# A change to a kernel

A Trainium2 kernel in raw Bass. Each change is traced through the code before it is run; then its result is given, and at the end why.

## The inputs

From the reference program:

~~~python
kernel_name = 'mk_flamingo_gated_d4_seqx_r8_6b99dd'
~~~

The reference program's inputs, by name, type and shape:

~~~text
x: float32 [8, 256, 128]
ctx_1024: float32 [8, 512, 128]
itok_BxS_8_8191: int32 [8, 256]
itok_BxS2_1_8191: int32 [8, 512]
mask_BxSxS2_if1: int32 [8, 256, 512]
mask_SxS2_bk0: bool [256, 512]
mask_BxS2_bk1: bool [8, 512]
g_xattn: float32 [4]
g_ffn: float32 [4]
L0_xattn_Wq: float32 [128, 128]
L0_xattn_bq: float32 [128]
L0_xattn_Wk: float32 [128, 128]
L0_xattn_bk: float32 [128]
L0_xattn_Wv: float32 [128, 128]
L0_xattn_bv: float32 [128]
L0_xattn_Wo: float32 [128, 128]
L0_xattn_bo: float32 [128]
L0_ffn_Wg: float32 [128, 8]
L0_ffn_W1: float32 [8, 128, 512]
L0_ffn_b1: float32 [8, 512]
L0_ffn_W2: float32 [8, 512, 128]
L0_ffn_b2: float32 [8, 128]
L1_xattn_w_query: float32 [128, 16, 64]
L1_xattn_b_query: float32 [16, 1, 64]
L1_xattn_w_value: float32 [128, 16, 64]
L1_xattn_b_value: float32 [16, 1, 64]
L1_xattn_w_key: float32 [128, 16, 64]
L1_xattn_b_key: float32 [16, 1, 64]
L1_xattn_w_projection: float32 [16, 128, 64]
L1_xattn_b_projection: float32 [1, 128]
L1_ffn_rhs: float32 [128, 128]
L2_xattn_W_q: float32 [128, 128]
L2_xattn_W_k: float32 [128, 128]
L2_xattn_W_v: float32 [128, 128]
L2_xattn_W_o: float32 [128, 128]
L2_ffn_router_W: float32 [128, 15]
L2_ffn_router_b: float32 [15]
L2_ffn_sW1: float32 [128, 128]
L2_ffn_sb1: float32 [128]
L2_ffn_sW2: float32 [128, 128]
L2_ffn_sb2: float32 [128]
L2_ffn_eW1: float32 [15, 128, 128]
L2_ffn_eb1: float32 [15, 128]
L2_ffn_eW2: float32 [15, 128, 128]
L2_ffn_eb2: float32 [15, 128]
L3_xattn_Wq: float32 [128, 128]
L3_xattn_bq: float32 [128]
L3_xattn_Wk: float32 [128, 128]
L3_xattn_bk: float32 [128]
L3_xattn_Wv: float32 [128, 128]
L3_xattn_bv: float32 [128]
L3_xattn_Wo: float32 [128, 128]
L3_xattn_bo: float32 [128]
L3_ffn_weight: float32 [128, 128]
L3_ffn_bias: float32 [128]
~~~

## The kernel

This version passes the check below. Parts that the changes do not touch are left out, as marked.

~~~python
from contextlib import ExitStack
import numpy as np
import concourse.bass as bass
from concourse import mybir
P = 128
B, S, S2, D = 8, 256, 512, 128
NTILE = B * S // P
QT = S // P
KT = S2 // P
CHUNK = 512
NCHUNK = B * S // CHUNK
HEADS = 16
# ... lines 13 to 31 left out
    def sb(self, name, shape, dt=F32):
        return self.stack.enter_context(self.nc.sbuf_tensor(f"{self.name}_{name}", shape, dt))
    def ps(self, name, shape, dt=F32):
        return self.stack.enter_context(self.nc.psum_tensor(f"{self.name}_{name}", shape, dt))
    def sem(self, name):
        handle = self.nc.alloc_semaphore(f"{self.name}_{name}")
        Phase.used.append(handle)
        return handle
# ... lines 40 to 50 left out
def load_phase(nc, io, res):
    with Phase(nc, "load") as ph:
        loaded, gates_in, gates_done = ph.sem("loaded"), ph.sem("gates_in"), ph.sem("gates_done")
        ones_done, cast_done = ph.sem("ones_done"), ph.sem("cast_done")
        raw_gates = ph.sb("raw_gates", [P, 8])
        res.qkv_in, res.ctx_in = ph.sem("qkv_in"), [ph.sem(f"ctx_in{i}") for i in range(CTX_LOADS)]
# ... lines 57 to 105 left out
    for _ in range(n):
# ... lines 107 to 115 left out
def norm_phase(nc, io, res, name, transposed=True, router=None):
# ... lines 117 to 197 left out
def layer0_attention(nc, io, res):
    scale = 1.0 / float(np.sqrt(L0_E))
# ... lines 200 to 204 left out
def attend_layer0(nc, io, res, outer, O, scale):
# ... lines 206 to 210 left out
    rows = L0_GROUPS * L0_HEADS
# ... lines 212 to 214 left out
    with Phase(nc, "a0a") as ph:
        first = ph.sb("first", [P, NTILE, 6 * rows])
# ... lines 217 to 248 left out
        res.stores = [(s, 96) for s in k_stored] + [(s, 16) for s in wk_stored + wv_stored]
# ... lines 250 to 263 left out
        with ph.block() as block:
            @block.gpsimd
            def _(pool):
# ... lines 267 to 269 left out
                def subtract(t, b):
# ... lines 271 to 273 left out
                def weighted(t, b):
# ... lines 275 to 318 left out
            def _(pe):
# ... lines 320 to 343 left out
                def bias(out, at, n):
# ... lines 345 to 514 left out
def project_out(nc, io, res, ph, O, wo_name, bo_name, gate, constants):
    wo = ph.sb("wo", [P, D])
# ... lines 517 to 592 left out
    def __init__(self, ph, io, res, E, top_k, w_name, b_name, constants=None):
        self.constants = constants
        self.io, self.res, self.E, self.top_k, self.w_name, self.b_name = io, res, E, top_k, w_name, b_name
# ... lines 596 to 605 left out
        self.w_in, self.logits, self.biased, self.topped, self.shifted, self.exped, self.summed, self.inverted, self.normed = (
            ph.sem(n) for n in ("router_in", "logits", "biased", "topped", "shifted", "exped", "summed", "inverted", "normed"))
# ... lines 608 to 657 left out
class LateValues:
    def __init__(self, ph, res, chunks, banks=None):
        self.res, self.chunks = res, chunks
# ... lines 661 to 681 left out
    def finish(self, sp):
# ... lines 683 to 708 left out
    first, pair, inv = ph.sb("first", [P, E]), ph.sb("pair", [P, NTILE]), ph.sb("inv", [P, NTILE])
# ... lines 710 to 829 left out
def queued_experts(nc, io, res, xn_dram, y_dram, weight, token, target):
# ... lines 831 to 834 left out
    with Phase(nc, "f0e") as ph:
# ... lines 836 to 853 left out
        weighted, added, zeroed, stats_done, aggr_done = ph.sem("weighted"), ph.sem("added"), ph.sem("zeroed"), ph.sem("stats_done"), ph.sem("aggr_done")
        with ph.block() as block:
            @block.sync
            def _(sp):
# ... lines 858 to 871 left out
                for c in range(NCHUNK):
                    rows = y_dram[2 * c * CHUNK:2 * (c + 1) * CHUNK]
# ... lines 874 to 964 left out
class SharedRouter(Router):
# ... lines 966 to 968 left out
        self.mask = ph.sb("mask", [P, NTILE, 15])
# ... lines 970 to 973 left out
    def vector(self, dve):
        super().vector(dve)
        mask, onehot, step = self.mask, self.onehot, self.step
# ... lines 977 to 1000 left out
def layer2_experts(nc, io, res):
    E = L2_EXPERTS
    LEAD, H_RING, B2_TURN = 3, 3, 6
    with Phase(nc, "f2") as outer:
# ... lines 1005 to 1007 left out
        with Phase(nc, "f2e") as ph:
# ... lines 1009 to 1018 left out
            with ph.block() as block:
                @block.tensor
                def _(pe):
                    def hide(e, c):
# ... lines 1023 to 1027 left out
                        pe.matmul(psH[n % H_RING][:], w1[:, e, :], res.xnT[:, c * CHUNK:(c + 1) * CHUNK], start=True, stop=True).then_inc(hidden, 1)
# ... lines 1029 to 1064 left out
                def _(act):
                    def hide(e):
                        if e == 0:
                            act.wait_ge(weights_in[0], 64)
                        for c in range(NCHUNK):
# ... lines 1070 to 1073 left out
                            act.activation(hT[e % (LEAD + 1)][:, c * CHUNK:(c + 1) * CHUNK], psH[n % H_RING][:], ACT.Relu, bias=b1[:, e:e + 1]).then_inc(acted, 1)
# ... lines 1075 to 1106 left out
HEAD_E = D // HEADS
PAIRS = HEADS // 2
COMBOS = ((0, 0), (0, 1), (0, 2), (1, 0), (1, 1), (2, 0))
HEAD_ROWS = len(COMBOS) * HEAD_E
GROUP_ROWS = 64
RUNS = ((0, 3), (3, 5), (5, 6))
N_COPIES = 6
RING = 3
V_COLS = 32
SLOT = HEAD_E + 1
QUAD = 4
QUADS = HEADS // QUAD
HALF = HEADS // 2
class LayerTwo:
    name, weights, keys, q_bias = "a2", "L2", 0, False
    scale = 1.0 / float(np.sqrt(HEAD_E))
    gate, sink, slopes = 2, 1.0, True
class LayerThree:
    name, weights, keys, q_bias = "a3", "L3", 1, True
    scale = float(D) ** -0.5
    gate, sink, slopes = 3, 0.0, False
def max_place(h, t):
    return (h // HALF * HALF + h % 2 * (HALF // 2) + h % HALF // 2) * QT + t
class NarrowBuffers:
    def __init__(self, nc, ph):
        self.k_op = [ph.sb(f"k_op{i}", [P, PAIRS, S2], BF16) for i in range(RING)]
        self.q_op = [ph.sb(f"q_op{i}", [P, PAIRS, S], BF16) for i in range(RING)]
        self.values = [ph.sb(f"values{i}", [P, KT, HEADS, V_COLS]) for i in range(RING)]
        self.wq, self.wv, self.wo = ([ph.sb(f"{n}{i}", [P, D]) for i in range(2)] for n in ("wq", "wv", "wo"))
        self.bq, self.bv, self.bo = ph.sb("bq", [P, 1]), ph.sb("bv", [P, 1]), ph.sb("bo", [1, D])
        self.pos_scr = nc.dram_tensor("pos_parts", [B, 3, S2], BF16).ap()
    def load_keys(self, sp, ks, u, r, sem):
        one = bass.ds(u, 1)
        for j in range(2):
            for first, end in RUNS:
                rows_j = slice(j * GROUP_ROWS + first * HEAD_E, j * GROUP_ROWS + end * HEAD_E)
                sp.dma_start(self.k_op[r][rows_j].rearrange("p t k -> p (t k)"),
                             ks[one, j, 0:end - first].rearrange("o c e t k -> (o c e) (t k)")).then_inc(sem, 16)
    def load_positions(self, sp, u, r, sem):
        for j, a in ((j, a) for j in range(2) for a in range(3)):
            at = j * GROUP_ROWS + HEAD_ROWS + 3 * a
            sp.dma_start(self.k_op[r][at:at + 3], self.pos_scr[bass.ds(u, 1)].rearrange("o c k -> (o c) k").unsqueeze(1).to_broadcast([3, PAIRS, S2])).then_inc(sem, 16)
# ... lines 1149 to 1151 left out
class NarrowConstants:
# ... lines 1153 to 1161 left out
    def sync(self, sp, io):
# ... lines 1163 to 1174 left out
        for r in range(RING):
            for j in range(2):
                at = j * GROUP_ROWS + HEAD_ROWS
                sp.dma_start(nb.q_op[r][at:at + 9], self.slopes_b[:, j * PAIRS:(j + 1) * PAIRS, :]).then_inc(self.placed, 16)
# ... lines 1179 to 1187 left out
    def vector(self, dve):
        p0, p1, p2 = (self.pos_parts[:, k, :] for k in range(3))
        cut = self.pos_cut
# ... lines 1191 to 1193 left out
        dve.tensor_copy(p0, self.posf[:]).then_inc(cut, 1)
        dve.wait_ge(cut, 2)
        dve.tensor_tensor(self.posr[:], self.posf[:], p0, ALU.subtract).then_inc(cut, 1)
# ... lines 1197 to 1199 left out
        dve.tensor_tensor(p2, self.posr[:], p1, ALU.subtract).then_inc(cut, 1)
# ... lines 1201 to 1239 left out
        pool.tensor_copy(nb.pad[:], self.pad_i[:]).then_inc(self.mask_done, 1)
        pool.wait_ge(self.mask_done, RING + 4)
def narrow_attention(nc, io, res, cfg):
    rows = HEAD_ROWS + (9 if cfg.slopes else 0)
    with Phase(nc, cfg.name) as ph:
# ... lines 1245 to 1252 stand in the diff
        madd = [ph.sb(f"madd{i}", [P, QT, S2], BF16) for i in range(RING)]
        maddT = [ph.sb(f"maddT{i}", [P, KT, S], BF16) for i in range(RING)]
        mx = [ph.sb(f"mx{i}", [P, HEADS * QT]) for i in range(RING)]
        max_rest = ph.sb("max_rest", [HALF * QT, P])
        max_parts = [ph.sb(f"max_parts{i}", [HALF * QT, 3, P], BF16) for i in range(2)]
        probs = ph.sb("probs", [P, 2 * QUAD, KT, S])
        OT = ph.sb("OT", [P, 2, S])
        den, rec = ph.sb("den", [P, 4, 4, 2]), ph.sb("rec", [P, 4, 4, 2])
        A = ph.sb("A", [P, QT, D])
        AT = ph.sb("AT", [P, S])
        junk = [ph.sb(f"junk{i}", [P, S2], BF16) for i in range(2)]
        carrier = [ph.sb(f"carrier{i}", [P, 1]) for i in range(2)]
        if cfg.slopes:
            mask_i = [ph.sb(f"mask{i}", [P, QT, S2], I32) for i in range(RING)]
# ... lines 1267 to 1270 left out
        psM = [ph.ps(f"psM{i}", [P, S2]) for i in range(2)]
        psE = [ph.ps(f"psE{i}", [P, 2, 2, S]) for i in range(2)]
        psO = ph.ps("psO", [P, 2, S])
        psX = ph.ps("psX", [P, CHUNK])
        stats_done, aggr_done = ph.sem("stats_done"), ph.sem("aggr_done")
        n_keys = 2 * len(RUNS) + 6 * cfg.slopes
        n_loads = n_keys + 2 * N_COPIES + 1
        biased, split = ph.sem("biased"), ph.sem("split")
        query_made, bias_scaled, bias_made, row_done = (ph.sem(n) for n in ("query_made", "bias_scaled", "bias_made", "row_done"))
        mask_in = [ph.sem(f"mask_in{i}") for i in range(RING)]
        loaded = [ph.sem(f"loaded{i}") for i in range(RING)]
        masked, half_masked = ph.sem("masked"), ph.sem("half_masked")
        max_scored, max_read = ph.sem("max_scored"), ph.sem("max_read")
        max_turned, max_split = ph.sem("max_turned"), ph.sem("max_split")
        max_in = [ph.sem(f"max_in{i}") for i in range(2)]
        v_made, v_out = ph.sem("v_made"), ph.sem("v_out")
        scored, exped, weighted = ph.sem("scored"), ph.sem("exped"), ph.sem("weighted")
# ... lines 1288 to 1296 stand in the diff
            if eng is nc.tensor:
                for v in range(2, B):
                    step(v, v % RING, v // RING, inner=True)
            else:
                with eng.Fori(0, (B - 2) // RING) as i:
# ... lines 1302 to 1307 stand in the diff
                def load_masks(u, r):
                    if cfg.slopes:
                        one = bass.ds(u, 1)
                        sp.dma_start(mask_i[r][:], io["mask"][one].rearrange("o (t p) k -> p (o t) k", p=P)).then_inc(mask_in[r], 16)
                        sp.dma_start(maskT_i[r][:], io["maskT"][one].rearrange("o (t p) q -> p (o t) q", p=P)).then_inc(mask_in[r], 16)
                def load_keys(u, r):
                    if u > 0:
                        nb.load_keys(sp, ks, u, r, loaded[r])
                        if cfg.slopes:
# ... lines 1317 to 1340 stand in the diff
                maxima(0, 0, 0)
                maxima(0, 0, 1)
                for v in range(2, B):
                    r = v % RING
                    sp.wait_ge(exped, (v - 2) * HEADS + 1)
                    load_masks(v, r)
                    load_keys(v, r)
                    load_queries(v, r)
# ... lines 1349 to 1353 left out
            def _(pool):
                def masks(u, r, turn, first):
                    if cfg.slopes:
                        pool.wait_ge(mask_in[r], 32 * (turn + 1))
                    if not first:
                        pool.wait_ge(exped, (u - RING + 1) * HEADS)
                    if cfg.slopes:
                        pool.tensor_scalar(madd[r][:], mask_i[r][:], 0.0, -BIG, ALU.is_equal, ALU.mult).then_inc(masked, 1)
                        pool.tensor_scalar(maddT[r][:], maskT_i[r][:], 0.0, -BIG, ALU.is_equal, ALU.mult).then_inc(masked, 1)
                    else:
                        pool.tensor_copy(padT_now[r][:], padT[:, bass.ds(u, 1), :].rearrange("p o k -> p (o k)")).then_inc(pad_taken, 1)
                        pool.tensor_tensor(madd[r][:], tri[:], pad[:, bass.ds(u, 1), :].to_broadcast([P, QT, S2]), ALU.mult).then_inc(pad_mixed, 1)
                        pool.wait_ge(pad_mixed, u + 1)
                        pool.tensor_scalar(madd[r][:], madd[r][:], BIG, None, ALU.subtract).then_inc(masked, 1)
                        pool.wait_ge(pad_taken, u + 1)
                        for t in range(KT):
                            last = pool.tensor_scalar(maddT[r][:, t, :], triT[:, t, :], padT_now[r][:, t:t + 1], BIG, ALU.mult, ALU.subtract)
# ... lines 1371 to 1381 stand in the diff
                    if n >= 2:
                        pe.wait_ge(biased, n - 1)
                    pe.matmul(psM[n % 2][:], wq[:], res.xnT[:, n * CHUNK:(n + 1) * CHUNK], start=True, stop=True).then_inc(query_made, 1)
# ... lines 1385 to 1390 stand in the diff
                        for g in range(2):
                            n = t * 2 + g
                            last = pe.transpose(psX[:, n * P:(n + 1) * P], OT[:, g, t * P:(t + 1) * P], res.ident[:])
                    last.then_inc(out_turned, 1)
                def turn_back(u):
                    pe.wait_ge(normed, 2 * u + 2)
                    for t in range(QT):
                        last = pe.transpose(psX[:, t * P:(t + 1) * P], A[:, t, :], res.ident[:])
                    last.then_inc(back_turned, 1)
                def project(u):
# ... lines 1401 to 1411 stand in the diff
                    if not (first and n < 2):
                        pe.wait_ge(max_read, v * HEADS * QT + n - 1)
                    group = slice(j * GROUP_ROWS, j * GROUP_ROWS + rows)
# ... lines 1415 to 1420 stand in the diff
                    if s % HALF == 0:
                        pe.wait_ge(max_in[s // HALF], 96 * (w + 1))
                    if not (first and s < 2):
                        pe.wait_ge(exped, w * HEADS + s - 1)
                    for k in range(2):
                        at = (s % 2 * 2 + k) * P
                        for j in range(2):
                            group = slice(j * GROUP_ROWS, j * GROUP_ROWS + rows + 3)
                            pe.matmul(psE[s % 2][:, j, k, :], k_op[r][group, s // 2, at:at + P], q_op[r][group, s // 2, :],
                                      start=(k == 0), stop=False, skip_group_check=True)
                def mask(r, s, j, row_group, last):
                    group = slice(row_group * GROUP_ROWS, (row_group + 1) * GROUP_ROWS)
                    return pe.matmul(psE[s % 2][:, j, :, :], res.identb[group, :], maddT[r][group, s % 2 * 2:s % 2 * 2 + 2, :],
                                     start=False, stop=last, skip_group_check=True)
                def weigh(w, r, quad, t, first):
                    if t == 0:
                        pe.wait_ge(exped, w * HEADS + (quad + 1) * QUAD)
                        if quad == 0 and not first:
                            pe.wait_ge(out_read, w)
                    g, s = quad // 2, quad % 2
                    for j in range(QUAD):
                        h = quad * QUAD + j
                        last = pe.matmul(psO[32 * j:32 * j + 32, g, :], values[r][:, t, h, :], probs[:, h % (2 * QUAD), t, :],
                                         start=(s == 0 and t == 0), stop=(s == 1 and t == KT - 1),
                                         tile_position=(0, 32 * j), skip_group_check=True)
# ... lines 1446 to 1479 stand in the diff
                                turn_out(v - 2)
                            if s == BACK_SLOT:
                                turn_back(v - 2)
                            if s == PROJECT_SLOT:
                                project(v - 2)
                        if take_max:
                            if s == MAX_SLOTS[0]:
                                if finish:
                                    pe.wait_ge(added, v - 1)
                                elif v >= 1:
                                    pe.wait_ge(max_split, 2 * n_split * v)
                                turn_maxima(v, r, 0)
                            if s == V_SLOT:
                                pe.wait_ge(max_split, 2 * n_split * v + n_split)
                                for t in range(KT):
                                    last = pe.matmul(psX[:, t * P:(t + 1) * P], cT[r][:, t * P:(t + 1) * P], wv[:], start=True, stop=True)
                                last.then_inc(v_made, 1)
                steps(pe, step)
                for t in range(KT):
                    weigh(B - 1, (B - 1) % RING, QUADS - 1, t, False)
                pe.wait_ge(added, B - 1)
                turn_out(B - 1)
                turn_back(B - 1)
                project(B - 1)
            @block.scalar
            def _(act):
                if cfg.q_bias:
# ... lines 1507 to 1515 stand in the diff
                def copy_back(u):
                    act.wait_ge(back_turned, u + 1)
                    act.copy(AT[:], psX[:, 0:S]).then_inc(back_copied, 1)
                def copy_values(v, r):
                    act.wait_ge(v_made, v + 1)
                    for s in range(2):
# ... lines 1522 to 1536 stand in the diff
                            if s == BACK_SLOT:
                                copy_back(v - 2)
                        if take_max and s == V_SLOT:
                            copy_values(v, r)
                steps(act, step)
                read_out(B - 1)
                copy_back(B - 1)
            @block.vector
            def _(dve):
                if cfg.q_bias:
                    dve.tensor_scalar(bqs[:], nb.bq[:], cfg.scale, None, ALU.mult).then_inc(bias_scaled, 1)
# ... lines 1548 to 1556 stand in the diff
                    dve.tensor_tensor(p2, y_rest[:], p1, ALU.subtract).then_inc(split, 1)
                if cfg.q_bias:
                    dve.wait_ge(bias_made, 1)
                    dve.tensor_tensor(bias_row[:], psX[0:1, 0:D], nb.bo[:], ALU.add).then_inc(row_done, 1)
                def normalise(u):
                    dve.wait_ge(out_turned, u + 1)
                    turned = psX[:].rearrange("p (n j m) -> p n j m", n=4, j=4)
                    dve.tensor_scalar(den[:], turned[:, :, :, HEAD_E:2 * SLOT:SLOT], cfg.sink, None, ALU.add).then_inc(den_done, 1)
                    dve.wait_ge(den_done, u + 1)
                    dve.reciprocal(rec[:], den[:]).then_inc(rec_done, 1)
                    dve.wait_ge(rec_done, u + 1)
                    for s in range(2):
                        dve.tensor_tensor(A[:].rearrange("p t (g s j c) -> p (t g) s j c", g=2, s=2, j=4)[:, :, s],
                                          turned[:, :, :, s * SLOT:s * SLOT + HEAD_E],
# ... lines 1571 to 1576 stand in the diff
                    t = s % 2
                    for j in range(2):
                        h = s // 2 * 2 + j
                        dve.wait_ge(max_scored, v * HEADS * QT + QT * s + j + 1)
                        dve.memset(carrier[j][:], 0.0)
                        dve.tensor_tensor_reduce(junk[j][:], psM[j][:], madd[r][:, t, :], 1.0, -3.0e38, ALU.add, ALU.max,
                                                 mx[r][:, max_place(h, t):max_place(h, t) + 1]).then_inc(max_read, 1)
                def split_max(v, half):
                    done = (2 * v + half) * n_split
                    dve.wait_ge(max_turned, 2 * v + half + 1)
                    m, parts = psX[0:HALF * QT, 0:P], max_parts[half]
                    dve.tensor_scalar(parts[:, 0, :], m, -1.0, None, ALU.mult).then_inc(max_split, 1)
                    dve.wait_ge(max_split, done + 1)
                    dve.scalar_tensor_tensor(max_rest[:], m, -1.0, parts[:, 0, :], ALU.mult, ALU.subtract).then_inc(max_split, 1)
                    dve.wait_ge(max_split, done + 2)
                    dve.tensor_copy(parts[:, 1, :], max_rest[:]).then_inc(max_split, 1)
                    dve.wait_ge(max_split, done + 3)
                    dve.tensor_tensor(parts[:, 2, :], max_rest[:], parts[:, 1, :], ALU.subtract).then_inc(max_split, 1)
                def step(v, r, turn, inner=False):
# ... lines 1596 to 1602 stand in the diff
                            tile_stats(dve, res, u * QT, QT, u * QT, stats_done, aggr_done)
                        if take_max:
                            maximum(v, r, s)
                        if take_exp and s == MAX_SLOTS[1]:
                            if inner or v >= 2:
                                dve.wait_ge(max_in[1], 96 * (v - 1))
                            split_max(v - 1, 1)
                        if finish:
                            if s == OUT_SLOT:
                                normalise(v - 2)
                            if s == PROJECT_SLOT:
                                add(v - 2)
                        if take_max and s == MAX_SLOTS[0]:
                            if inner or v >= 1:
                                dve.wait_ge(max_in[0], 96 * v)
                            split_max(v, 0)
                steps(dve, step)
                normalise(B - 1)
                add(B - 1)
                dve.wait_ge(added, B)
                tile_stats(dve, res, (B - 1) * QT, QT, (B - 1) * QT, stats_done, aggr_done)
                dve.wait_ge(aggr_done, NTILE)
WIDE_E = 64
WIDE_V = HEADS * WIDE_E
W_PAIRS = HEADS // 2
VC = WIDE_V // CHUNK
def layer1_attention(nc, io, res):
    scale = 1.0 / float(np.sqrt(WIDE_E))
# ... lines 1631 to 1633 left out
    with Phase(nc, "a1") as ph:
        wq, q_bias, wo, bias_row = res.wq1, res.q_bias, res.wo1, res.bias_row1
# ... lines 1636 to 1644 left out
        probs = [ph.sb(f"probs{i}", [P, 2, KT, S]) for i in range(2)]
# ... lines 1646 to 1649 left out
        psM = [ph.ps(f"psM{i}", [P, S2]) for i in range(2)]
        psE = [ph.ps(f"psE{i}", [P, 2, 2, S]) for i in range(halves)]
        psO = ph.ps("psO", [P, 2, S])
        psX = ph.ps("psX", [P, CHUNK])
# ... lines 1654 to 1659 left out
        max_in = [ph.sem(f"max_in{i}") for i in range(2)]
        scored, exped, weighted, o_read = ph.sem("scored"), ph.sem("exped"), ph.sem("weighted"), ph.sem("o_read")
# ... lines 1662 to 1665 left out
        TURN_SLOTS, PROJECT_SLOT = (5, 1), 2
# ... lines 1667 to 1677 left out
        def load(eng, dst, src, b, sem):
            rows = src[bass.ds(b, 1)].rearrange("o p a k -> (o p) (a k)")
            eng.dma_start(dst[:].rearrange("p a k -> p (a k)"), rows).then_inc(sem, 16)
# ... lines 1681 to 1683 left out
        def place(p, j, t):
            half, p = p // (W_PAIRS // 2), p % (W_PAIRS // 2)
            return half * HALF * QT + (j * W_PAIRS // 2 + p) * QT + t
        with ph.block() as block:
            @block.sync
            def _(sp):
                def maxima(b, r, half):
                    sp.wait_ge(max_cast, 2 * b + half + 1)
                    n, pairs = HALF, slice(half * W_PAIRS // 2, (half + 1) * W_PAIRS // 2)
                    for j in range(2):
                        row = max_row[r][j * WIDE_E:j * WIDE_E + 1, pairs, :].rearrange("o a (t q) -> o (a t) q", q=P)
                        sp.dma_start(row, max_b[half][j * n:(j + 1) * n, :]).then_inc(max_in[half], 16)
# ... lines 1696 to 1723 left out
            def _(pool):
# ... lines 1725 to 1729 left out
                def pairs(w, r, first):
                    for p in range(W_PAIRS):
# ... lines 1732 to 1738 left out
                        pool.wait_ge(exped, (n + 1) * halves)
                        pool.tensor_tensor(half_sum[:], probs[p % 2][:, :, 0:2, :], probs[p % 2][:, :, 2:4, :], ALU.add).then_inc(halved, 1)
                        if not (first and p < 2):
                            pool.wait_ge(weighted, 2 * (n - 1))
# ... lines 1743 to 1752 left out
            def _(pe):
                def query(v, p):
                    pe.matmul(psQ, wq[:, p * P:(p + 1) * P], res.xnT[:, bass.ds(v * S, S)], start=True, stop=True).then_inc(q_made, 1)
                def maximum(v, r, p, t, first):
                    g = 2 * p + t
                    pe.wait_ge(q_cast, v * W_PAIRS + p + 1)
                    pe.wait_ge(part_cast, v * W_PAIRS + p + 1)
                    if not first:
                        pe.wait_ge(max_read, 2 * (v * groups + g))
                    elif g >= M_SETS:
                        pe.wait_ge(max_read, 2 * (g - M_SETS + 1))
                    for j in range(2):
                        group = slice(j * WIDE_E, (j + 1) * WIDE_E)
                        pe.matmul(max_bank(g, j, first), qb[r][group, p, t * P:(t + 1) * P], kb[p % K_RING][group, :], start=True, stop=True).then_inc(max_scored, 1)
                def turn_maxima(v, r, half):
                    pe.wait_ge(max_read, 2 * (v * groups + (half + 1) * W_PAIRS))
                    pe.transpose(psT, mx[r][:, half * HALF * QT:(half + 1) * HALF * QT], res.ident[:]).then_inc(max_turned, 1)
                def score(w, r, p, half, first):
                    if p % (W_PAIRS // 2) == 0 and half == 0:
                        pe.wait_ge(max_in[p // (W_PAIRS // 2)], 32 * (w + 1))
                    if not (first and p == 0):
                        pe.wait_ge(exped, (w * W_PAIRS + p - 1) * halves + half + 1)
                    elif half == 0:
                        pe.wait_ge(max_read, 2 * (groups - 1))
                    for k in range(2):
                        at = (2 * half + k) * P
                        for j in range(2):
                            group = slice(j * WIDE_E, (j + 1) * WIDE_E)
                            pe.matmul(psE[half][:, j, k, :], kT[r][group, p, at:at + P], qT[r][group, p, :],
                                      start=(k == 0), stop=False, skip_group_check=True)
                    for j in range(2):
                        group = slice(j * WIDE_E, (j + 1) * WIDE_E)
                        pe.matmul(psE[half][:, j], res.onesb[group, :], max_row[r][group, p, :].unsqueeze(1).to_broadcast([WIDE_E, 2, S]),
                                  start=False, stop=True, skip_group_check=True).then_inc(scored, 1)
                def weigh(w, r, p, first):
                    n = w * W_PAIRS + p
                    pe.wait_ge(exped, (n + 1) * halves)
                    if not (first and p == 0):
                        pe.wait_ge(o_read, n)
                    for k in range(KT):
                        for j in range(2):
                            at = p * P + j * WIDE_E
                            pe.matmul(psO[j * WIDE_E:(j + 1) * WIDE_E, 0, :], values[r][:, k, at:at + WIDE_E], probs[p % 2][:, j, k, :],
                                      start=(k == 0), stop=False, tile_position=(0, j * WIDE_E), skip_group_check=True)
                    pe.wait_ge(summed, n + 1)
                    for j in range(2):
                        pe.matmul(psO[j * WIDE_E:(j + 1) * WIDE_E, 1, :], res.ones[:, 0:WIDE_E], key_sum[p % 2][:, j, :],
                                  start=False, stop=True, tile_position=(0, j * WIDE_E), skip_group_check=True).then_inc(weighted, 1)
# ... lines 1801 to 1808 left out
                def step(v, r, turn, inner=False):
                    take_max, take_exp, finish = inner or v < B, inner or v >= 1, inner or v >= 2
                    first, before = not inner and v <= 1, 1 - r
# ... lines 1812 to 1815 left out
                    for p in range(W_PAIRS):
                        if p == 0 and take_exp:
                            maximum(v - 1, before, W_PAIRS - 1, 1, not inner and v == 1)
                            pe.wait_ge(k_in[before], 16 * (turn + 1 - before))
# ... lines 1820 to 1858 left out
            def _(act):
# ... lines 1860 to 1874 left out
                def step(v, r, turn, inner=False):
                    take_max, take_exp, finish = inner or v < B, inner or v >= 1, inner or v >= 2
                    first, before = not inner and v <= 1, 1 - r
# ... lines 1878 to 1901 left out
            def _(dve):
# ... lines 1903 to 1915 left out
                def maximum(v, r, p, t, first=False):
                    n = v * groups + 2 * p + t
                    dve.wait_ge(max_scored, 2 * n + 2)
                    for j in range(2):
                        at = place(p, j, t)
                        dve.tensor_reduce(mx[r][:, at:at + 1], max_bank(2 * p + t, j, first), AX.X, ALU.max).then_inc(max_read, 1)
                def step(v, r, turn, inner=False):
                    take_max, take_exp, finish = inner or v < B, inner or v >= 1, inner or v >= 2
                    first, before = not inner and v <= 1, 1 - r
# ... lines 1925 to 2057 left out
def layer3_ternary(nc, io, res):
    with Phase(nc, "q3") as ph:
# ... lines 2060 to 2065 left out
        bias = ph.sb("bias", [P, D])
# ... lines 2067 to 2145 left out
def more_layouts(a, io):
    split = lambda w: w.reshape(w.shape[0], D // L0_E, L0_E).transpose(0, 2, 1)
# ... lines 2148 to 2176 left out
    for part in range(3):
# ... lines 2178 to 2186 left out
def build(nc, io):
    res = Resident()
    with Phase(nc, "res") as ph:
        res.X = ph.sb("X", [P, NTILE, D])
        res.xn = ph.sb("xn", [P, NTILE, D])
        res.xnT = ph.sb("xnT", [P, NTILE * P])
        res.stats, res.mv = ph.sb("stats", [P, NTILE, 6]), ph.sb("mv", [P, NTILE, 2])
        res.gates = ph.sb("gates", [P, 8])
        res.ident = ph.sb("ident", [P, P])
        res.identb = ph.sb("identb", [P, P], BF16)
        res.ones = ph.sb("ones", [P, P])
        res.onesb = ph.sb("onesb", [P, P], BF16)
        with Phase(nc, "ahead") as pa:
            res.wq1 = pa.sb("wq1", [P, WIDE_V])
            res.q_bias = pa.sb("q_bias", [P, W_PAIRS])
            res.wo1 = pa.sb("wo1", [P, W_PAIRS, D])
            res.bias_row1 = pa.sb("bias_row1", [1, D])
            res.keys = [nc.dram_tensor(f"keys{i}", [B, 2, 3, HEAD_E, PAIRS, S2], BF16).ap() for i in (2, 3)]
# ... lines 2205 to 2207 left out
            res.y_dram = nc.dram_tensor("f0_y", [2 * NTILE * P + L0_EXPERTS * L0_CAPACITY, D], F32).ap()
# ... lines 2209 to 2269 left out
~~~

## The check

Each version is built for the chip and then run in the instruction-level simulator with its race detector on. The run must end, and the outputs must be finite and agree with the reference within bounds. A version can fail by a data race, a semaphore race, a deadlock, NaN or inf, wrong values, a read of memory that it has not written, or a refusal by the build. The simulator fills memory that was never written with NaN and refuses most reads of bytes that still belong to an earlier tile.

## Change 1, to the kernel above

~~~diff
--- before.py
+++ after.py
@@ -1245,8 +1245,9 @@
         ks = res.keys[cfg.keys]
         nb = res.narrow
         k_op, q_op, values, wq, wv, wo = nb.k_op, nb.q_op, nb.values, nb.wq[cfg.keys], nb.wv[cfg.keys], nb.wo[cfg.keys]
-        bias_row, bqs = ph.sb("bias_row", [1, D]), ph.sb("bqs", [P, 1])
-        y = [ph.sb(f"y{i}", [P, CHUNK]) for i in range(2)]
+        bias_row, bqs, bias_tile = ph.sb("bias_row", [1, D]), ph.sb("bqs", [P, 1]), ph.sb("bias_tile", [P, D])
+        bias_spread, bias_tiled, bias_added = ph.sem("bias_spread"), ph.sem("bias_tiled"), ph.sem("bias_added")
+        y = [ph.sb(f"y{i}", [P, CHUNK]) for i in range(NCHUNK)]
         y_rest = ph.sb("y_rest", [P, CHUNK])
         y_parts = [ph.sb(f"y_parts{i}", [P, 3, CHUNK], BF16) for i in range(NCHUNK)]
         cT = [ph.sb(f"cT{i}", [P, S2]) for i in range(RING)]
@@ -1288,9 +1289,18 @@
         out_read, out_turned, den_done, rec_done, normed = (ph.sem(n) for n in ("out_read", "out_turned", "den_done", "rec_done", "normed"))
         back_turned, back_copied, projected, added = (ph.sem(n) for n in ("back_turned", "back_copied", "projected", "added"))
         pad_taken, pad_mixed = ph.sem("pad_taken"), ph.sem("pad_mixed")
-        MAX_SLOTS, READ_SLOT, OUT_SLOT, BACK_SLOT, PROJECT_SLOT, V_SLOT = (10, 1), 3, 5, 7, 9, 12
-        STATS_SLOT = PROJECT_SLOT - 1
+        LAG = 13
+        MAX_SLOTS, READ_SLOT, OUT_SLOT, BACK_SLOT, PROJECT_SLOT, V_SLOT = (8, 0), 1, 3, 5, 7, 11
+        def scored_now(v, r, s):
+            return (v - 1, (r - 1) % RING, s + HEADS - LAG) if s < LAG else (v, r, s - LAG)
+        STATS_SLOT = LAG - B + 1
         n_split = 4
+        def query_rows(eng, u, r, j):
+            n, b = u // 2, u % 2
+            for part, (first, end) in enumerate(RUNS):
+                for c in range(first, end):
+                    at = j * GROUP_ROWS + c * HEAD_E
+                    eng.dma_start(q_op[r][at:at + HEAD_E], y_parts[n][j * GROUP_ROWS:(j + 1) * GROUP_ROWS, part, b * S:(b + 1) * S]).then_inc(loaded[r], 16)
         def steps(eng, step):
             step(0, 0, 0)
             step(1, 1, 0)
@@ -1302,6 +1312,12 @@
                     for k in range(RING):
                         step(RING * i + 2 + k, (2 + k) % RING, i + (2 + k) // RING, inner=True)
             step(B, B % RING, 0)
+        def maxima_rows(eng, r, half, j):
+            n = HALF // 2
+            for c in range(3):
+                at = j * GROUP_ROWS + rows + c
+                eng.dma_start(q_op[r][at:at + 1, half * n:(half + 1) * n, :].rearrange("o h (t q) -> o (h t) q", q=P),
+                              max_parts[half][j * n * QT:(j + 1) * n * QT, c, :]).then_inc(max_in[half], 16)
         with ph.block() as block:
             @block.sync
             def _(sp):
@@ -1317,24 +1333,16 @@
                             nb.load_positions(sp, u, r, loaded[r])
                     sp.dma_start(cT[r][:], io["ctxT"][:, bass.ds(u * S2, S2)]).then_inc(loaded[r], 16)
                 def load_queries(u, r):
-                    n, b = u // 2, u % 2
-                    sp.wait_ge(split, 4 * n + 4)
-                    for part, (first, end) in enumerate(RUNS):
-                        for c in range(first, end):
-                            for j in range(2):
-                                at = j * GROUP_ROWS + c * HEAD_E
-                                sp.dma_start(q_op[r][at:at + HEAD_E], y_parts[n][j * GROUP_ROWS:(j + 1) * GROUP_ROWS, part, b * S:(b + 1) * S]).then_inc(loaded[r], 16)
+                    sp.wait_ge(split, 4 * (u // 2) + 4)
+                    for j in range(2):
+                        query_rows(sp, u, r, j)
                 def maxima(v, r, half):
                     sp.wait_ge(max_split, (2 * v + half + 1) * n_split)
-                    n = HALF // 2
-                    for c in range(3):
-                        for j in range(2):
-                            at = j * GROUP_ROWS + rows + c
-                            sp.dma_start(q_op[r][at:at + 1, half * n:(half + 1) * n, :].rearrange("o h (t q) -> o (h t) q", q=P),
-                                         max_parts[half][j * n * QT:(j + 1) * n * QT, c, :]).then_inc(max_in[half], 16)
+                    maxima_rows(sp, r, half, 0)
                 load_masks(0, 0)
                 load_keys(0, 0)
-                load_queries(0, 0)
+                sp.wait_ge(split, 4)
+                query_rows(sp, 0, 0, 0)
                 load_masks(1, 1)
                 load_keys(1, 1)
                 load_queries(1, 1)
@@ -1371,11 +1379,17 @@
                         last.then_inc(masked, 1)
                 for u in range(RING):
                     masks(u, u, 0, True)
-                with pool.Fori(1, 2) as i:
-                    for r in range(RING):
-                        masks(RING * i + r, r, i, False)
-                for u in range(2 * RING, B):
-                    masks(u, u % RING, u // RING, False)
+                if cfg.q_bias:
+                    pool.wait_ge(bias_tiled, 1)
+                    for t in range(NTILE):
+                        pool.tensor_tensor(res.X[:, t, :], res.X[:, t, :], bias_tile[:], ALU.add).then_inc(bias_added, 1)
+                for v in range(B):
+                    pool.wait_ge(max_split, (2 * v + 1) * n_split)
+                    maxima_rows(pool, v % RING, 0, 1)
+                    if RING <= v + 2 < B:
+                        masks(v + 2, (v + 2) % RING, (v + 2) // RING, False)
+                    pool.wait_ge(max_split, (2 * v + 2) * n_split)
+                    maxima_rows(pool, v % RING, 1, 1)
             @block.tensor
             def _(pe):
                 for n in range(NCHUNK):
@@ -1385,6 +1399,9 @@
                 if cfg.q_bias:
                     pe.matmul(psX[0:1, 0:D], nb.bv[:], wo[:], start=True, stop=True).then_inc(bias_made, 1)
                 pe.wait_ge(biased, NCHUNK)
+                if cfg.q_bias:
+                    pe.wait_ge(row_done, 1)
+                    pe.matmul(psX[:, 0:D], res.ones[0:1, :], bias_row[:], start=True, stop=True).then_inc(bias_spread, 1)
                 def turn_out(u):
                     pe.wait_ge(out_read, u + 1)
                     for t in range(QT):
@@ -1401,11 +1418,7 @@
                     pe.wait_ge(back_copied, u + 1)
                     for t in range(QT):
                         y = psX[:, t * P:(t + 1) * P]
-                        if cfg.q_bias:
-                            if t == 0:
-                                pe.wait_ge(row_done, 1)
-                            pe.matmul(y, res.ones[0:1, :], bias_row[:], start=True, stop=False)
-                        last = pe.matmul(y, AT[:, t * P:(t + 1) * P], wo[:], start=not cfg.q_bias, stop=True)
+                        last = pe.matmul(y, AT[:, t * P:(t + 1) * P], wo[:], start=True, stop=True)
                     last.then_inc(projected, 1)
                 def maximum(v, r, s, j, first):
                     n = QT * s + j
@@ -1415,6 +1428,8 @@
                     pe.matmul(psM[j][:], q_op[r][group, s // 2, s % 2 * P:(s % 2 + 1) * P], k_op[r][group, s // 2, :],
                               start=True, stop=True).then_inc(max_scored, 1)
                 def turn_maxima(v, r, half):
+                    if cfg.q_bias and r == 0 and half == 0:
+                        pe.wait_ge(bias_tiled, 1)
                     pe.wait_ge(max_read, (v * HEADS + (half + 1) * HALF) * QT)
                     pe.transpose(psX[0:HALF * QT, 0:P], mx[r][:, half * HALF * QT:(half + 1) * HALF * QT], res.ident[:]).then_inc(max_turned, 1)
                 def score(w, r, s, first):
@@ -1446,34 +1461,37 @@
                     if t == KT - 1:
                         last.then_inc(weighted, 1)
                 def step(v, r, turn, inner=False):
-                    take_max, take_exp, finish = inner or v < B, inner or v >= 1, inner or v >= 2
-                    before, first = (r - 1) % RING, not inner and v <= 1
+                    take_max, after_first, finish = inner or v < B, inner or v >= 1, inner or v >= 2
                     if take_max:
-                        if first and v == 0:
+                        if not inner and v == 0:
                             pe.wait_ge(nb.first_keys, 16 * n_keys)
                         pe.wait_ge(loaded[r], 16 * (n_loads * (turn + 1) - (n_keys if r == 0 else 0)))
-                    if take_exp:
-                        pe.wait_ge(masked, v * 2)
+                    if after_first:
                         pe.wait_ge(v_out, 2 * v)
-                    for s in range(HEADS):
+                    for s in range(HEADS if take_max else LAG):
+                        w, at, es = scored_now(v, r, s)
+                        take_exp = after_first or s >= LAG
+                        first = not inner and v == (0 if s >= LAG else 1)
                         if take_exp:
-                            score(v - 1, before, s, first)
-                            mask(before, s, 0, 0, False)
-                            mask(before, s, 1, 1, False).then_inc(half_masked, 1)
+                            if es == 0:
+                                pe.wait_ge(masked, 2 * (w + 1))
+                            score(w, at, es, first)
+                            mask(at, es, 0, 0, False)
+                            mask(at, es, 1, 1, False).then_inc(half_masked, 1)
                         if take_max:
                             for j in range(2):
-                                maximum(v, r, s, j, first and v == 0)
+                                maximum(v, r, s, j, not inner and v == 0)
                         if take_exp:
-                            pe.wait_ge(half_masked, (v - 1) * HEADS + s + 1)
-                            mask(before, s, 1, 0, True)
-                            mask(before, s, 0, 1, True).then_inc(scored, 1)
-                        quad, t = s // QUAD - 1, s % QUAD
+                            pe.wait_ge(half_masked, w * HEADS + es + 1)
+                            mask(at, es, 1, 0, True)
+                            mask(at, es, 0, 1, True).then_inc(scored, 1)
+                        quad, t = es // QUAD - 1, es % QUAD
                         if quad >= 0 and take_exp:
-                            weigh(v - 1, before, quad, t, first)
-                        if quad < 0 and finish:
-                            weigh(v - 2, (r - 2) % RING, QUADS - 1, t, False)
-                        if take_exp and s == MAX_SLOTS[1]:
-                            turn_maxima(v - 1, before, 1)
+                            weigh(w, at, quad, t, first)
+                        if quad < 0 and (inner or w >= 1):
+                            weigh(w - 1, (at - 1) % RING, QUADS - 1, t, False)
+                        if after_first and s == MAX_SLOTS[1]:
+                            turn_maxima(v - 1, (r - 1) % RING, 1)
                         if finish:
                             if s == OUT_SLOT:
                                 pe.wait_ge(max_split, 2 * n_split * v)
@@ -1507,9 +1525,12 @@
                     act.wait_ge(bias_scaled, 1)
                 for n in range(NCHUNK):
                     act.wait_ge(query_made, n + 1)
-                    if n >= 2:
-                        act.wait_ge(split, 4 * (n - 1))
-                    act.activation(y[n % 2][:], psM[n % 2][:], ACT.Identity, bias=bqs[:] if cfg.q_bias else 0.0, scale=cfg.scale).then_inc(biased, 1)
+                    act.activation(y[n][:], psM[n % 2][:], ACT.Identity, bias=bqs[:] if cfg.q_bias else 0.0, scale=cfg.scale).then_inc(biased, 1)
+                act.wait_ge(split, 4)
+                query_rows(act, 0, 0, 1)
+                if cfg.q_bias:
+                    act.wait_ge(bias_spread, 1)
+                    act.activation(bias_tile[:], psX[:, 0:D], ACT.Copy, scale=res.gates[:, cfg.gate:cfg.gate + 1]).then_inc(bias_tiled, 1)
                 def read_out(u):
                     act.wait_ge(weighted, (u + 1) * QUADS)
                     act.copy(OT[:], psO[:]).then_inc(out_read, 1)
@@ -1522,15 +1543,15 @@
                         act.copy(values[r][:].rearrange("p k (g s j) m -> p (k g) s j m", g=2, s=2)[:, :, s, :, s * SLOT:s * SLOT + HEAD_E],
                                  psX[:].rearrange("p (n s j c) -> p n s j c", s=2, j=4, c=HEAD_E)[:, :, s]).then_inc(v_out, 1)
                 def step(v, r, turn, inner=False):
-                    take_max, take_exp, finish = inner or v < B, inner or v >= 1, inner or v >= 2
-                    for s in range(HEADS):
-                        if take_exp:
-                            n = (v - 1) * HEADS + s
-                            act.wait_ge(scored, n + 1)
-                            if not (not inner and v == 1 and s < 2 * QUAD):
-                                act.wait_ge(weighted, (v - 1) * QUADS + s // QUAD - 1)
-                            head, k = s // 2 * 2 % (2 * QUAD), s % 2 * 2
-                            act.activation(probs[:, head:head + 2, k:k + 2, :], psE[s % 2][:], ACT.Exp).then_inc(exped, 1)
+                    take_max, after_first, finish = inner or v < B, inner or v >= 1, inner or v >= 2
+                    for s in range(HEADS if take_max else LAG):
+                        w, _, es = scored_now(v, r, s)
+                        if after_first or s >= LAG:
+                            act.wait_ge(scored, w * HEADS + es + 1)
+                            if inner or w > 0 or es >= 2 * QUAD:
+                                act.wait_ge(weighted, w * QUADS + es // QUAD - 1)
+                            head, k = es // 2 * 2 % (2 * QUAD), es % 2 * 2
+                            act.activation(probs[:, head:head + 2, k:k + 2, :], psE[es % 2][:], ACT.Exp).then_inc(exped, 1)
                         if finish:
                             if s == READ_SLOT:
                                 read_out(v - 2)
@@ -1548,9 +1569,9 @@
                 for n in range(NCHUNK):
                     dve.wait_ge(biased, n + 1)
                     p0, p1, p2 = (y_parts[n][:, k, :] for k in range(3))
-                    dve.tensor_copy(p0, y[n % 2][:]).then_inc(split, 1)
+                    dve.tensor_copy(p0, y[n][:]).then_inc(split, 1)
                     dve.wait_ge(split, 4 * n + 1)
-                    dve.tensor_tensor(y_rest[:], y[n % 2][:], p0, ALU.subtract).then_inc(split, 1)
+                    dve.tensor_tensor(y_rest[:], y[n][:], p0, ALU.subtract).then_inc(split, 1)
                     dve.wait_ge(split, 4 * n + 2)
                     dve.tensor_copy(p1, y_rest[:]).then_inc(split, 1)
                     dve.wait_ge(split, 4 * n + 3)
@@ -1571,6 +1592,8 @@
                                           rec[:, :, :, s:s + 1].to_broadcast([P, 4, 4, HEAD_E]), ALU.mult).then_inc(normed, 1)
                 def add(u):
                     dve.wait_ge(projected, u + 1)
+                    if cfg.q_bias:
+                        dve.wait_ge(bias_added, NTILE)
                     x = res.X[:, bass.ds(u * QT, QT), :].rearrange("p t d -> p (t d)")
                     dve.scalar_tensor_tensor(x, psX[:, 0:S], res.gates[:, cfg.gate:cfg.gate + 1], x, ALU.mult, ALU.add).then_inc(added, 1)
                 def maximum(v, r, s):
@@ -1596,7 +1619,7 @@
                     take_max, take_exp, finish = inner or v < B, inner or v >= 1, inner or v >= 2
                     if take_max:
                         dve.wait_ge(masked, 2 * v + 1)
-                    for s in range(HEADS):
+                    for s in range(HEADS if take_max else LAG):
                         if not inner and v == B and STATS_SLOT <= s < STATS_SLOT + B - 1:
                             u = s - STATS_SLOT
                             dve.wait_ge(added, u + 1)
~~~

### Trace

1. The hunks in order.
- Setup: adds `bias_tile` [P, D] and the semaphores `bias_spread`, `bias_tiled`, `bias_added`; `y` grows from 2 to NCHUNK = 4 buffers.
- Slots: `LAG = 13`, new slot numbers, `scored_now`, `STATS_SLOT` = 6, helper `query_rows`.
- Helper `maxima_rows` for one j, incrementing `max_in[half]`.
- Sync: `load_queries` uses the helper; `maxima` sends only j = 0; batch 0 queries send only j = 0.
- GpSimd: a bias add into `res.X`; the mask loop is merged with the j = 1 maxima DMAs.
- Tensor setup: a matmul spreads `bias_row` into `psX`; `project` loses its bias matmul; `turn_maxima` gains a wait on `bias_tiled`.
- Tensor step: scores of batch w run at slots 13..15 of step w and slots 0..12 of step w+1.
- Scalar: no `split` wait before writing `y[n]`, j = 1 query rows of batch 0, `bias_tile`, the same lag for the exponentials.
- Vector: `y[n]`, a `bias_added` wait in `add`, a shorter last step.

2. `y`: 4 buffers, chunk n writes `y[n]` once. The removed `act.wait_ge(split, 4 * (n - 1))` protected reuse of `y[n % 2]`, which is gone. `psM[n % 2]` reuse is still ordered by `pe.wait_ge(biased, n - 1)`. Growth is 2 x 2 KiB for `y` plus 512 bytes for `bias_tile` per partition; the total cannot be formed from what is printed.

3. `scored_now`: v = 0, s = 13 gives w = 0, es = 0; s = 15 gives es = 2; v = 1, s = 0 gives w = 0, es = 3; s = 12 gives es = 15. In step 8 the range is 13 slots, so es = 3..15 of batch 7. All 16 scores per batch appear once and in order. `psE[s % 2]` takes es, and the scalar side uses `psE[es % 2]`, so the parities agree.

4. Does the lagged `weigh` lock against `read_out`? At step v = w+1, s = 1, es = 4: the tensor engine issues the scores first, then `weigh(w, at, 0, 0)`, which waits `out_read` >= w. The scalar engine does exp es = 4 after `weighted` >= 4w, met by the t = 3 weighing at s = 0, then `read_out(v - 2)` at `READ_SLOT` 1. It closes. Probs reuse: es = 0..3 of batch w waits `weighted` >= 4w - 1, which covers quad 2 of batch w-1, the previous user of heads 0..3.

5. `psX` sequence in a step: half-1 transpose at 0, out at 3, back at 5, project at 7, half-0 transpose at 8, values at 11. The waits between them include `max_split` >= 8v before out, `added` >= v - 1 before slot 8, `max_split` >= 8v + 4 before slot 11, and `v_out` >= 2v at the start of a step. For the new bias spread, `row_done` precedes the matmul, and `bias_tiled` precedes `turn_maxima(0, 0, 0)`. These close.

6. Statistics: in step 8, slots 6..12 give u = 0..6; u = 6 at slot 12 waits `added` >= 7, and `add(6)` ran at slot 7. This closes.

7. Counts split between queues. `loaded[0]`: 6 copies from sync plus 6 from scalar still make 2 x `N_COPIES`. `max_in[half]`: 3 DMAs from sync plus 3 from GpSimd, 16 each, make 96. The Trainium skill's DMA page says only the full increment means that all data landed, and the waits ask for 96(w+1). Neither half alone (48) meets the first wait.

8. Bias add: GpSimd handles `res.X` and `bias_tile`, both SBUF, so no PSUM rule is touched; `bias_tile` is written by the scalar engine before `bias_tiled`. The vector engine reads X in `add` after `bias_added` >= NTILE = 16. This closes for LayerThree.

9. Who supplies the first 96 of `max_in[0]`? The tensor engine at step 0, s = 13 runs `score` with es = 0, which has `pe.wait_ge(max_in[s // HALF], 96 * (w + 1))`, so 96. Sync supplies 48 through `maxima(0, 0, 0)` after `max_split` >= 4. The other 48 must come from GpSimd's `maxima_rows(pool, v % RING, 0, 1)` at v = 0.

10. What runs on the GpSimd queue before that? First `for u in range(RING): masks(u, u, 0, True)`, with u = 0, 1, 2. For LayerTwo (`slopes` True) `masks(2, 2, 0, True)` begins with `pool.wait_ge(mask_in[r], 32 * (turn + 1))`, which is `mask_in[2]` >= 32. Question: can that be met before the maxima rows of batch 0 are sent?

11. `mask_in[2]` is incremented only by `load_masks(2, 2)`. Sync's printed order is `load_masks(0, 0)`, ..., `load_masks(1, 1)`, ..., `load_queries(1, 1)`, `maxima(0, 0, 0)`, `maxima(0, 0, 1)`, then the loop from v = 2. The old hunk ends at line 1340 and the listing resumes with `maxima(0, 0, 0)`, so no line between them preloads batch 2. In the loop, `sp.wait_ge(exped, (v - 2) * HEADS + 1)` asks for `exped` >= 1 before `load_masks(2, 2)`.

12. `exped` reaches 1 only after the exponential of batch 0, es = 0, which waits `scored` >= 1, which needs the score of step 9, which needs `max_in[0]` = 96. Sync is held even earlier: `maxima(0, 0, 1)` waits `max_split` >= 8. That needs the vector engine's `split_max(0, 1)` at step 1, s = 0, and so `turn_maxima(0, 0, 1)` from the tensor engine, which is still stopped at step 0, s = 13.

13. State at the stop: GpSimd waits `mask_in[2]` at 0; `max_in[0]` stands at 48; the tensor engine waits for 96; the scalar engine waits `scored` >= 1; sync waits `max_split` >= 8 with the value at 4. Every one is waiting on another. In the old code all six maxima DMAs came from sync, so GpSimd sitting in `masks(2)` held nothing up; moving three behind it closes the cycle.

14. Could the omitted lines break it? `mask_in` is local and created after lines 1267 to 1270, and lines 1349 to 1353 follow the sync loop's loads; none can fill `mask_in[2]` ahead of that wait. The LayerThree path has no `mask_in` wait, so it would escape, but LayerTwo belongs to the same kernel.

15. Later trips, had the start passed: GpSimd at v sends half 0, then `masks(v + 2)` needs the load gated by `exped` >= 16v + 1, which needs only `max_in[0]` of batch v, already sent. Those trips make progress. The fault is in the three prologue masks.

16. The ring of waits is fixed by program order on each queue and holds on every schedule. No possible race found above comes earlier. The forecast is a hang in the first batch of the LayerTwo attention, with the GpSimd queue stopped in `masks(2, 2, 0, True)`.

Verdict before the run: it deadlocks (chance of passing: 3 in 100).

### Result

The version deadlocked.

~~~text
DeadlockException: Deadlock detected!
simulate(): machine quiescent with 62 timeline(s) still parked — deadlock:
  core 0 I-11139: parked on SemWait { wait: SyncWait { sync_type: semaphore, id: 164, ant_name: Some("a2_scored"), wait_mode: sem_ge_imm, wait_value: Some(1), wait_reg: None }, receive_overhead_ns: 8 }
  core 0 I-11675: parked on SemWait { wait: SyncWait { sync_type: semaphore, id: 156, ant_name: Some("a2_max_scored"), wait_mode: sem_ge_imm, wait_value: Some(27), wait_reg: None }, receive_overhead_ns: 7 }
[cut]
~~~

## Trying a fix

Steps 9 to 13 found it. The printed `a2_scored` >= 1 is the scalar engine's; `a2_max_scored` >= 27 is 2 * 13 + 1, the vector engine at slot 13 of step 0. The remaining lines are cut. Batch 2's masks must follow batch 0's first `maxima_rows`.

~~~diff
--- before.py
+++ after.py
@@ -1378,5 +1378,5 @@
                             last = pool.tensor_scalar(maddT[r][:, t, :], triT[:, t, :], padT_now[r][:, t:t + 1], BIG, ALU.mult, ALU.subtract)
                         last.then_inc(masked, 1)
-                for u in range(RING):
+                for u in range(2):
                     masks(u, u, 0, True)
                 if cfg.q_bias:
@@ -1387,6 +1387,6 @@
                     pool.wait_ge(max_split, (2 * v + 1) * n_split)
                     maxima_rows(pool, v % RING, 0, 1)
-                    if RING <= v + 2 < B:
-                        masks(v + 2, (v + 2) % RING, (v + 2) // RING, False)
+                    if v + 2 < B:
+                        masks(v + 2, (v + 2) % RING, (v + 2) // RING, v + 2 < RING)
                     pool.wait_ge(max_split, (2 * v + 2) * n_split)
                     maxima_rows(pool, v % RING, 1, 1)
~~~

GpSimd now completes `max_in[0]` to 96 before waiting for `mask_in[2]`. Scores 0 to 7 of batch 0 then need nothing further from it, so `max_split` reaches 8 and sync loads batch 2; GpSimd builds those masks and sends half 1. Masks keep their order, so `masked`, `pad_mixed` and `pad_taken` counts hold, and space is unchanged. The left-out sync lines and a later race or value fault that the hang hid are the main risks. Chance of passing: 77 in 100.

The patched version stopped with an error in the simulator.

~~~text
RuntimeError: Attempt to update semaphore #160 a2_max_in0 in software dma but it must start at 0 and instead its value is 16
~~~

### A second try, on top of the first

The first try's deadlock no longer shows; the run now meets an error which that hang hid. Semaphore #160, `a2_max_in0`, already holds 16 when a software DMA first updates it. The change lets `maxima_rows` increment `max_in[half]` from sync and from GpSimd. After `max_split` reaches 4 both send half 0, and one sync copy had landed before GpSimd's first. The Trainium skill's DMA page gives a DMA semaphore one dedicated use, starting from 0. Step 7 checked only the sum. Both halves need a GpSimd semaphore of their own: three copies of 16 per batch, so 48 on each side. The tensor wait and both waits before `split_max` must ask for both. `loaded[0]` is shared only by sync and scalar, which issue hardware DMAs, so it stays.

~~~diff
--- before.py
+++ after.py
@@ -1285,4 +1285,5 @@
         max_turned, max_split = ph.sem("max_turned"), ph.sem("max_split")
         max_in = [ph.sem(f"max_in{i}") for i in range(2)]
+        max_in_pool = [ph.sem(f"max_in_pool{i}") for i in range(2)]
         v_made, v_out = ph.sem("v_made"), ph.sem("v_out")
         scored, exped, weighted = ph.sem("scored"), ph.sem("exped"), ph.sem("weighted")
@@ -1318,5 +1319,5 @@
                 at = j * GROUP_ROWS + rows + c
                 eng.dma_start(q_op[r][at:at + 1, half * n:(half + 1) * n, :].rearrange("o h (t q) -> o (h t) q", q=P),
-                              max_parts[half][j * n * QT:(j + 1) * n * QT, c, :]).then_inc(max_in[half], 16)
+                              max_parts[half][j * n * QT:(j + 1) * n * QT, c, :]).then_inc((max_in, max_in_pool)[j][half], 16)
         with ph.block() as block:
             @block.sync
@@ -1435,5 +1436,6 @@
                 def score(w, r, s, first):
                     if s % HALF == 0:
-                        pe.wait_ge(max_in[s // HALF], 96 * (w + 1))
+                        pe.wait_ge(max_in[s // HALF], 48 * (w + 1))
+                        pe.wait_ge(max_in_pool[s // HALF], 48 * (w + 1))
                     if not (first and s < 2):
                         pe.wait_ge(exped, w * HEADS + s - 1)
@@ -1629,5 +1631,6 @@
                         if take_exp and s == MAX_SLOTS[1]:
                             if inner or v >= 2:
-                                dve.wait_ge(max_in[1], 96 * (v - 1))
+                                dve.wait_ge(max_in[1], 48 * (v - 1))
+                                dve.wait_ge(max_in_pool[1], 48 * (v - 1))
                             split_max(v - 1, 1)
                         if finish:
@@ -1638,5 +1641,6 @@
                         if take_max and s == MAX_SLOTS[0]:
                             if inner or v >= 1:
-                                dve.wait_ge(max_in[0], 96 * v)
+                                dve.wait_ge(max_in[0], 48 * v)
+                                dve.wait_ge(max_in_pool[0], 48 * v)
                             split_max(v, 0)
                 steps(dve, step)
~~~

Each GpSimd semaphore starts at 0 and has one issuer. Waits for 48 on both sides count the same six copies as the old 96. The vector engine waits for both before it rewrites `max_parts[half]`, so the next batch's increments follow the counted ones. Two more semaphores per phase are small against the 256 on the core, of which some are reserved. Remaining risks are a left-out line that assumes the old count, reuse of semaphores between phases, and a race past batch 0, which has not run yet. Chance of passing: 76 in 100.

The patched version passed the check.

The pass confirms the two patches together; the separate counting was not run with the old prologue, and no version was run on a chip. They cure both faults and keep the split issue. In LayerThree batch 2's masks can no longer start ahead of batch 0's first rows; in LayerTwo they lose nothing, because their load already waits for `exped` >= 1, which needs those rows. "One sync copy had landed" goes beyond the message: it gives the value 16, which can only be sync's, but not which copies supplied it. All printed waits on `max_in` in this phase were changed.

## Why change 1 failed

Two rules decide the case. The first, from the code: a queue runs its waits in program order, so every wait in front of the GpSimd rows also holds back the tensor engine that counts them. Before the change, all six copies of a half came from sync, and GpSimd could stand in `masks(2, 2, 0, True)` without delaying them.

The second comes from the simulator's error: a semaphore that a software DMA updates must be at 0 when the first such DMA updates it. The copies sent from GpSimd are software DMAs and those from sync are hardware DMAs, and nothing holds sync's increments back until GpSimd's first, so one semaphore per half cannot serve both as they are issued here. Before the change sync alone raised `max_in[half]`. A correct sum of increments does not meet this rule, and the deadlock hid the breach.

A chip would hang on the first fault too: the Trainium skill's page on debugging hangs names unsatisfiable semaphore waits as a usual cause.

The trace in hindsight. The forecast of a hang in the first batch was right, and steps 9 to 13 decided it.

Step 7 added the two halves to 96 and stopped there. The sum is right, but a software DMA and a hardware DMA may not share the semaphore in this way, so a second fault stood behind the first.

Step 11, "incremented only by `load_masks(2, 2)`": `load_masks(5, 2)` also increments `mask_in[2]`, but it is issued later on the same queue, so the finding stands.

Step 15, "needs only `max_in[0]` of batch v": the tensor engine also waits for `masked` >= 2(v + 1) just before `score` and, for v >= 1, for `exped` >= 16v - 1 inside it, which needs `max_in[1]` of batch v - 1. That step also rests on left-out lines 1349 to 1353, where later `maxima` calls are not printed; so does part of step 14. Its conclusion that the fault lay in the prologue masks missed the shared semaphore. So did step 14: LayerThree escapes the cycle, but its copies share `max_in` in the same way.

The runs settle the first question of a shared `max_in`: with the cycle gone, it still failed. The patched version passed.

To carry over. When DMAs that a consumer waits for move to another engine's queue, list every wait ahead of them on that queue, prologue included, and check that none needs that consumer to have advanced past its wait for them. If software and hardware DMAs now feed one wait, give each kind its own semaphore and wait for both, and check that the software DMAs' semaphore is at 0 when the first of them updates it.
